# A change to a kernel

A Trainium2 kernel in Tile for eight cores. Each change is traced through the code before it is run; then its result is given, and at the end why.

## The reference

~~~python
import numpy as np
import jax
import jax.numpy as jnp
def _softmax(x, axis=-1):
    return jax.nn.softmax(x, axis=axis)
def _gelu(x):
    return jax.nn.gelu(x, approximate=True)
def _silu(x):
    return jax.nn.silu(x)
def _sigmoid(x):
    return jax.nn.sigmoid(x)
def _layernorm(x, axis=-1, eps=1e-05):
    m = jnp.mean(x, axis=axis, keepdims=True)
    v = jnp.var(x, axis=axis, keepdims=True)
    return (x - m) / jnp.sqrt(v + eps)
def _scatter_add(tgt, idx, src, axis=0):
    return tgt.at[idx].add(src)
def _segment_sum(src, seg, n):
    return jax.ops.segment_sum(src, seg, n)
kernel_name = 'mk_cond_seq_d1_seqx_r2_45b632'
def setup_float32(seed: int=0):
    np.random.seed(seed)
    _w = jnp.asarray
    def _rec_inputs():
        import jax
        import jax.numpy as jnp
        _rk = jax.random.key(0)
        x = -0.0002928 + 1 * jax.random.normal(jax.random.fold_in(_rk, 1), (2, 2048, 512), jnp.float32)
        _lenS = 2048 - jax.random.randint(jax.random.fold_in(_rk, 7), (2,), 0, max(1, 2048 // 4) + 1, jnp.int32)
        _lenS2 = 2048 - jax.random.randint(jax.random.fold_in(_rk, 8), (2,), 0, max(1, 2048 // 4) + 1, jnp.int32)
        cond_1024 = 0.0061147 + 1.02565 * jax.random.normal(jax.random.fold_in(_rk, 11), (2, 512), jnp.float32)
        return (x, cond_1024)
    x, cond_1024 = _rec_inputs()
    def _L0_cond_setup():
        import jax, jax.numpy as jnp
        import numpy as np
        D = 512
        H = 16
        HD = 4 * D
        B, T = (4, 512)
        EPS = 1e-05
        def _layernorm(x, g, b):
            mu = jnp.mean(x, axis=-1, keepdims=True)
            var = jnp.mean(jnp.square(x - mu), axis=-1, keepdims=True)
            return (x - mu) * jax.lax.rsqrt(var + EPS) * g + b
        def _attention(x, Wqkv, Wproj, bproj):
            b, t, c = x.shape
            hd = c // H
            qkv = (x @ Wqkv).reshape(b, t, 3, H, hd).transpose(2, 0, 3, 1, 4)
            q, k, v = (qkv[0], qkv[1], qkv[2])
            scale = hd ** (-0.5)
            scores = jnp.einsum('bhqd,bhkd->bhqk', q, k) * scale
            causal = jnp.tril(jnp.ones((t, t), bool))
            scores = jnp.where(causal, scores, -jnp.inf)
            attn = jax.nn.softmax(scores, axis=-1)
            out = jnp.einsum('bhqk,bhkd->bhqd', attn, v)
            out = out.transpose(0, 2, 1, 3).reshape(b, t, c)
            return out @ Wproj + bproj
        key = jax.random.key(0)
        ks = jax.random.split(key, 12)
        s = 0.02
        return {'x': jax.random.normal(ks[0], (B, T, D), jnp.float32), 'condition': jax.random.normal(ks[1], (B, D), jnp.float32), 'Wqkv': jax.random.normal(ks[2], (D, 3 * D), jnp.float32) * s, 'Wproj': jax.random.normal(ks[3], (D, D), jnp.float32) * s, 'bproj': jnp.zeros((D,), jnp.float32), 'W1': jax.random.normal(ks[4], (D, HD), jnp.float32) * s, 'b1': jnp.zeros((HD,), jnp.float32), 'W2': jax.random.normal(ks[5], (HD, D), jnp.float32) * s, 'b2': jnp.zeros((D,), jnp.float32), 'g1': jnp.ones((D,), jnp.float32), 'be1': jnp.zeros((D,), jnp.float32), 'g2': jnp.ones((D,), jnp.float32), 'be2': jnp.zeros((D,), jnp.float32), 'Wada': jax.random.normal(ks[6], (D, 6 * D), jnp.float32) * s, 'bada': jax.random.normal(ks[7], (6 * D,), jnp.float32) * s}
    _L0_cond_all = _L0_cond_setup()
    _L0_cond_in = {k: v for k, v in _L0_cond_all.items() if k in ('Wqkv', 'Wproj', 'bproj', 'W1', 'b1', 'W2', 'b2', 'g1', 'be1', 'g2', 'be2', 'Wada', 'bada')}
    del _L0_cond_all
    return {'x': x, 'cond_1024': cond_1024, 'L0_cond_Wqkv': _L0_cond_in['Wqkv'], 'L0_cond_Wproj': _L0_cond_in['Wproj'], 'L0_cond_bproj': _L0_cond_in['bproj'], 'L0_cond_W1': _L0_cond_in['W1'], 'L0_cond_b1': _L0_cond_in['b1'], 'L0_cond_W2': _L0_cond_in['W2'], 'L0_cond_b2': _L0_cond_in['b2'], 'L0_cond_g1': _L0_cond_in['g1'], 'L0_cond_be1': _L0_cond_in['be1'], 'L0_cond_g2': _L0_cond_in['g2'], 'L0_cond_be2': _L0_cond_in['be2'], 'L0_cond_Wada': _L0_cond_in['Wada'], 'L0_cond_bada': _L0_cond_in['bada']}
def reference_float32(x, cond_1024, L0_cond_Wqkv, L0_cond_Wproj, L0_cond_bproj, L0_cond_W1, L0_cond_b1, L0_cond_W2, L0_cond_b2, L0_cond_g1, L0_cond_be1, L0_cond_g2, L0_cond_be2, L0_cond_Wada, L0_cond_bada):
    import jax
    import jax.numpy as jnp
    def _L0_cond_ref(x, condition, Wqkv, Wproj, bproj, W1, b1, W2, b2, g1, be1, g2, be2, Wada, bada):
        import jax, jax.numpy as jnp
        import numpy as np
        D = 512
        H = 16
        HD = 4 * D
        B, T = (4, 512)
        EPS = 1e-05
        def _layernorm(x, g, b):
            mu = jnp.mean(x, axis=-1, keepdims=True)
            var = jnp.mean(jnp.square(x - mu), axis=-1, keepdims=True)
            return (x - mu) * jax.lax.rsqrt(var + EPS) * g + b
        def _attention(x, Wqkv, Wproj, bproj):
            b, t, c = x.shape
            hd = c // H
            qkv = (x @ Wqkv).reshape(b, t, 3, H, hd).transpose(2, 0, 3, 1, 4)
            q, k, v = (qkv[0], qkv[1], qkv[2])
            scale = hd ** (-0.5)
            scores = jnp.einsum('bhqd,bhkd->bhqk', q, k) * scale
            causal = jnp.tril(jnp.ones((t, t), bool))
            scores = jnp.where(causal, scores, -jnp.inf)
            attn = jax.nn.softmax(scores, axis=-1)
            out = jnp.einsum('bhqk,bhkd->bhqd', attn, v)
            out = out.transpose(0, 2, 1, 3).reshape(b, t, c)
            return out @ Wproj + bproj
        mod = jax.nn.silu(condition) @ Wada + bada
        sh_a, sc_a, gt_a, sh_m, sc_m, gt_m = jnp.split(mod, 6, axis=1)
        xn = _layernorm(x, g1, be1)
        xm = xn * (1.0 + sc_a[:, None, :]) + sh_a[:, None, :]
        x = x + gt_a[:, None, :] * _attention(xm, Wqkv, Wproj, bproj)
        xn = _layernorm(x, g2, be2)
        xm = xn * (1.0 + sc_m[:, None, :]) + sh_m[:, None, :]
        h = jax.nn.gelu(xm @ W1 + b1, approximate=False)
        x = x + gt_m[:, None, :] * (h @ W2 + b2)
        return x
    x = _L0_cond_ref(x, cond_1024, L0_cond_Wqkv, L0_cond_Wproj, L0_cond_bproj, L0_cond_W1, L0_cond_b1, L0_cond_W2, L0_cond_b2, L0_cond_g1, L0_cond_be1, L0_cond_g2, L0_cond_be2, L0_cond_Wada, L0_cond_bada)
    return x
_drawn_inputs = setup_float32
def setup_float32(seed=0):
    import zlib
    import numpy as np
    out = dict(_drawn_inputs(seed))
    spreads = {'L0_cond_bproj': (0.0, 0.29),
     'L0_cond_b1': (0.0, 0.536),
     'L0_cond_b2': (0.0, 0.315),
     'L0_cond_g1': (1.0, 0.6),
     'L0_cond_be1': (0.0, 0.8),
     'L0_cond_g2': (1.0, 0.6),
     'L0_cond_be2': (0.0, 0.8)}
    factors = {'L0_cond_Wqkv': 3.22, 'L0_cond_Wproj': 3.374, 'L0_cond_bada': 8.0}
    for name, (base, spread) in spreads.items():
        noise = np.random.default_rng([zlib.crc32(name.encode()), seed]).standard_normal(out[name].shape)
        drawn = base * np.exp(spread * noise) if base else spread * noise
        out[name] = jnp.asarray(drawn.astype(out[name].dtype))
    for name, factor in factors.items():
        out[name] = (out[name] * factor).astype(out[name].dtype)
    return out
def setup_inputs():
    return {k: jnp.asarray(v).astype(jnp.bfloat16) for k, v in setup_float32(0).items()}
def reference(**inputs):
    out = reference_float32(**{k: v.astype(jnp.float32) for k, v in inputs.items()})
    return jax.tree.map(lambda v: v.astype(jnp.bfloat16), out)
~~~

## The kernel

This version passes the check below.

~~~python
from contextlib import ExitStack
import concourse.bass as bass
from concourse import mybir
from concourse.kernels.custom_comms.operand import DstId, remote_transfer
from concourse.libnrt import TRN2_NUM_CORES_PER_NODE, PhysicalAddress, get_dma_mask_from_physical, logical_to_physical_core_id
BF = mybir.dt.bfloat16
F32 = mybir.dt.float32
I32 = mybir.dt.int32
ALU = mybir.AluOpType
ACTF = mybir.ActivationFunctionType
ENG = mybir.EngineType
GROUPS = [list(range(8))]
D = 512
T = 2048
SCALE = 32.0 ** -0.5
def input_shard_spec():
    return {"x": (None, None, None)}
def gather_plan(node_parity):
    phys = [logical_to_physical_core_id(lg, node_parity, trn_type="TRN2") for lg in range(TRN2_NUM_CORES_PER_NODE)]
    plan = {}
    for lg, ph in enumerate(phys):
        root = phys[lg - lg % 8]
        plan[ph] = (lg % 8, root, get_dma_mask_from_physical(ph, root))
    arrivals = {}
    for rank, root, mask in plan.values():
        arrivals[root] = arrivals.get(root, 0) + bin(mask).count("1")
    return plan, arrivals
class Lag:
    def __init__(self, n):
        self.n = n
class Filler:
    def __init__(self):
        self.q = []
        self.now = 0
    def add(self, name, gen):
        self.q.append([name, gen, 0])
    def step(self, only=None):
        for e in list(self.q):
            if e[2] > self.now or (only and e[0] != only):
                continue
            try:
                c = next(e[1])
            except StopIteration:
                self.q.remove(e)
                return 0.0
            if isinstance(c, Lag):
                e[2] = self.now + c.n
                return 0.0
            self.q.remove(e)
            self.q.append(e)
            return c
        return None
    def run(self, budget):
        while budget > 0:
            c = self.step()
            if c is None:
                return 0.0
            budget -= c
        return budget
    def flush(self, name=None):
        while self.q and (name is None or any(e[0] == name for e in self.q)):
            if self.step(only=name) is None:
                self.now += 1
def kernel(tc, ins, outs):
    nc = tc.nc
    x, cond = ins["x"], ins["cond_1024"]
    Wqkv, Wproj, bproj = ins["L0_cond_Wqkv"], ins["L0_cond_Wproj"], ins["L0_cond_bproj"]
    W1, b1, W2, b2 = ins["L0_cond_W1"], ins["L0_cond_b1"], ins["L0_cond_W2"], ins["L0_cond_b2"]
    g1, be1, g2, be2 = ins["L0_cond_g1"], ins["L0_cond_be1"], ins["L0_cond_g2"], ins["L0_cond_be2"]
    Wada, bada = ins["L0_cond_Wada"], ins["L0_cond_bada"]
    out = outs[0]
    pid = nc.partition_id()
    bsel = nc.snap(nc.s_assert_within(pid >> 2, 0, 1))
    hg = nc.snap(nc.s_assert_within(pid & 3, 0, 3))
    with ExitStack() as es:
        cst = es.enter_context(tc.sbuf_pool(name="cst", bufs=1))
        wk = es.enter_context(tc.sbuf_pool(name="wk", bufs=2))
        ppool = es.enter_context(tc.sbuf_pool(name="pp", bufs=3))
        ps_av = es.enter_context(tc.psum_pool(name="ps_av", bufs=1))
        ps_g = es.enter_context(tc.psum_pool(name="ps_g", bufs=2))
        rows = cst.tile([24, 128], BF, name="rows")
        r4 = lambda ap: ap.rearrange("(k c) -> k c", c=128)
        xb = cst.tile([128, 16, D], BF, name="xb")
        xv = x.rearrange("b (n p) f -> b p n f", p=128)[bass.ds(bsel, 1)].rearrange("b p n f -> (b p) n f")
        wada = cst.tile([128, 4, 1024], BF, name="wada")
        wadb = cst.tile([128, 4, 2048], BF, name="wadb", tag="big")
        wadav = Wada.rearrange("(k p) n -> p k n", p=128)
        wq = cst.tile([128, 4, 3, 128], BF, name="wq")
        wqv = Wqkv.rearrange("(k p) (j h c) -> p k j h c", p=128, j=3, c=128)
        nc.sync.dma_start(out=wada[:, :, 0:512], in_=wadav[:, :, 0:512])
        nc.scalar.dma_start(out=rows[0:8, :], in_=cond.rearrange("b (k c) -> (b k) c", c=128))
        nc.scalar.dma_start(out=rows[8:16, :], in_=r4(bada[0:1024]))
        nc.scalar.dma_start(out=rows[16:20, :], in_=r4(g1))
        nc.scalar.dma_start(out=rows[20:24, :], in_=r4(be1))
        nc.scalar.preload_act_table_set("natural_log_exp_and_others")
        nc.sync.dma_start(out=xb[:, 0:4, :], in_=xv[:, 0:4, :])
        nc.sync.dma_start(out=wada[:, :, 512:1024], in_=wadav[:, :, 512:1024])
        for j in (1, 0, 2):
            nc.sync.dma_start(out=wq[:, :, j, :], in_=wqv[:, :, j, bass.ds(hg, 1), :].rearrange("p k h c -> p k (h c)"))
        nc.sync.dma_start(out=xb[:, 4:8, :], in_=xv[:, 4:8, :])
        nc.sync.dma_start(out=wadb[:], in_=wadav[:, :, 1024:3072])
        b1r = cst.tile([16, 128], BF, name="b1r")
        nc.sync.dma_start(out=b1r[:], in_=r4(b1))
        vecs = cst.tile([128, 8, D], BF, name="vecs")
        nc.sync.dma_start(out=vecs[:, 0:4, :], in_=bada[1024:3072].rearrange("(o n f) -> o n f", o=1, f=D).broadcast_to([128, 4, D]))
        for c in range(2, 4):
            nc.sync.dma_start(out=xb[:, 4 * c:4 * c + 4, :], in_=xv[:, 4 * c:4 * c + 4, :])
        for i, v in enumerate((bproj, b2, g2, be2)):
            nc.sync.dma_start(out=vecs[:, 4 + i, :], in_=v.rearrange("(o f) -> o f", o=1).broadcast_to([128, D]))
        xr = cst.tile([128, 4, D], BF, name="xr")
        for b in range(2):
            for q in range(4):
                src = x[b].rearrange("(q t s a) f -> s q t a f", q=4, t=4, s=8)[bass.ds(pid, 1)][:, q].rearrange("s t a f -> (s t) a f")
                nc.sync.dma_start(out=xr[64 * b:64 * b + 64, q, :], in_=src)
        wp = cst.tile([128, 4, D], BF, name="wp")
        nc.sync.dma_start(out=wp[:], in_=Wproj.rearrange("(k p) n -> p k n", p=128))
        w1 = cst.tile([128, 4, 2048], BF, name="w1")
        nc.sync.dma_start(out=w1[:], in_=W1.rearrange("(k p) n -> p k n", p=128))
        w2 = cst.tile([128, 16, D], BF, name="w2")
        nc.sync.dma_start(out=w2[:], in_=W2.rearrange("(k p) n -> p k n", p=128))
        ident = cst.tile([128, 128], BF, name="ident")
        nc.gpsimd.memset(ident[:], 0.0)
        nc.gpsimd.affine_select(out=ident[:], in_=ident[:], pattern=[[-1, 128]], compare_op=ALU.not_equal, fill=1.0, base=0, channel_multiplier=1)
        cap = cst.tile([128, 4, 128], BF, name="cap")
        nc.gpsimd.memset(cap[:], 3e38)
        nc.gpsimd.affine_select(out=cap[:], in_=cap[:], pattern=[[0, 4], [1, 128]], compare_op=ALU.is_ge, fill=0.0, base=0, channel_multiplier=-1)
        vv = cst.tile([128, 16, 4, 33], BF, name="vv")
        nc.gpsimd.memset(vv[:, :, :, 32:33], 1.0)
        epsc = cst.tile([128, 1], F32, name="epsc")
        nc.vector.memset(epsc[:], 1e-5)
        zero = cst.tile([128, 512], BF, name="zero")
        nc.vector.memset(zero[:], 0.0)
        es.enter_context(tc.manual_schedule(engines={ENG.PE, ENG.Activation, ENG.DVE, ENG.Pool}))
        warm = ps_g.tile([128, 512], F32, name="warm", tag="g")
        def warm_up(n):
            for _ in range(n):
                nc.tensor.matmul(warm[:], lhsT=zero[:, 0:128], rhs=zero[:], start=True, stop=True)
        def ln_stats(src, st):
            for i, t in enumerate(src):
                nc.vector.bn_stats(st[0][:, i, :], t)
            for i, t in enumerate(src):
                nc.vector.bn_aggr(st[1][:, i, :], st[0][:, i, :])
        def ln_rstd(st):
            nc.scalar.activation(st[2][:], st[1][:, :, 1], ACTF.Ln, bias=epsc[:])
            nc.scalar.activation(st[2][:], st[2][:], ACTF.Exp, scale=-0.5)
        def ln_shift(st):
            nc.vector.scalar_tensor_tensor(st[3][:], st[1][:, :, 0], -1.0, st[2][:], ALU.mult, ALU.mult)
        def ln_tiles(n):
            return [wk.tile([128, n, 6], F32, name=f"st{n}"), wk.tile([128, n, 2], F32, name=f"mv{n}"),
                    wk.tile([128, n], F32, name=f"rs{n}"), wk.tile([128, n], F32, name=f"nm{n}")]
        def normalise(c, st, tiles):
            for i in tiles:
                nc.vector.tensor_scalar(xb[:, 4 * c + i, :], xb[:, 4 * c + i, :], st[2][:, i:i + 1], st[3][:, i:i + 1], op0=ALU.mult, op1=ALU.add)
        def part(st, lo, hi):
            return [t[:, lo:hi] for t in st]
        qT = cst.tile([128, T], BF, name="qT")
        kT = cst.tile([128, T], BF, name="kT")
        warm_up(4)
        tp = ps_g.tile([128, 24], BF, name="tp", tag="g")
        nc.tensor.transpose(tp[:], rows[:], ident[0:24, 0:24])
        warm_up(14)
        cols = cst.tile([128, 24], F32, name="cols")
        nc.vector.tensor_copy(cols[:], tp[:])
        sgm = cst.tile([128, 8], F32, name="sgm")
        nc.vector.tensor_scalar(sgm[:], cols[:, 0:8], -80.0, None, op0=ALU.max)
        nc.scalar.activation(sgm[:], sgm[:], ACTF.Exp, scale=-1.0)
        nc.vector.tensor_scalar(sgm[:], sgm[:], 1.0, None, op0=ALU.add)
        nc.vector.reciprocal(sgm[:], sgm[:])
        sil = cst.tile([128, 2, 4], BF, name="sil")
        nc.vector.tensor_tensor(sil[:].rearrange("p b k -> p (b k)"), cols[:, 0:8], sgm[:], ALU.mult)
        st0 = ln_tiles(4)
        for lo in (0, 2):
            ln_stats([xb[:, lo + i, :] for i in range(2)], part(st0, lo, lo + 2))
            ln_rstd(part(st0, lo, lo + 2))
        for lo in (0, 2):
            ln_shift(part(st0, lo, lo + 2))
            normalise(0, st0, (lo,))
            i = lo + 1
            nc.scalar.activation(xb[:, i, :], xb[:, i, :], ACTF.Identity, scale=st0[2][:, i:i + 1], bias=st0[3][:, i:i + 1])
        mps = ps_g.tile([128, 8, 2], F32, name="mps", tag="g")
        for ct in range(8):
            for k in range(4):
                nc.tensor.matmul(mps[:, ct, :], lhsT=wada[:, k, 128 * ct:128 * ct + 128], rhs=sil[:, :, k], start=(k == 0), stop=(k == 3))
        moda = cst.tile([128, 8], F32, name="moda")
        nc.vector.tensor_tensor(moda[:], mps[:, :, bass.ds(bsel, 1)].rearrange("p c o -> p (c o)"), cols[:, 8:16], ALU.add)
        G1 = cst.tile([128, 4], F32, name="G1")
        S1 = cst.tile([128, 4], F32, name="S1")
        nc.vector.scalar_tensor_tensor(G1[:], moda[:, 4:8], 1.0, cols[:, 16:20], ALU.add, ALU.mult)
        nc.vector.scalar_tensor_tensor(S1[:], moda[:, 4:8], 1.0, cols[:, 20:24], ALU.add, ALU.mult)
        nc.vector.tensor_tensor(S1[:], S1[:], moda[:, 0:4], ALU.add)
        xmT0 = wk.tile([128, 4, 512], BF, name="xmT")
        def modulate(c, dst, ct, t_ps):
            if c < 2 and ct % 2:
                nc.scalar.activation(dst, t_ps, ACTF.Identity, scale=G1[:, ct:ct + 1], bias=S1[:, ct:ct + 1])
            else:
                nc.vector.tensor_scalar(dst, t_ps, G1[:, ct:ct + 1], S1[:, ct:ct + 1], op0=ALU.mult, op1=ALU.add)
        with tc.psum_pool(name="ps_t", bufs=1) as ps_t:
            t4 = [ps_t.tile([128, 512], BF, name=f"t4{ct}") for ct in range(4)]
            for i in range(4):
                for ct in range(4):
                    nc.tensor.transpose(t4[ct][:, 128 * i:128 * i + 128], xb[:, i, 128 * ct:128 * ct + 128], ident[:])
            for ct in range(4):
                modulate(0, xmT0[:, ct, :], ct, t4[ct][:])
        ps_s = es.enter_context(tc.psum_pool(name="ps_s", bufs=1))
        pk = ps_g.tile([128, 512], F32, name="pk", tag="g")
        pq = ps_g.tile([128, 512], F32, name="pq", tag="g")
        for k in range(4):
            nc.tensor.matmul(pk[:], lhsT=wq[:, k, 1, :], rhs=xmT0[:, k, :], start=(k == 0), stop=(k == 3))
            nc.tensor.matmul(pq[:], lhsT=wq[:, k, 0, :], rhs=xmT0[:, k, :], start=(k == 0), stop=(k == 3))
        st1 = ln_tiles(4)
        ln_stats([xb[:, 4 + i, :] for i in range(2)], part(st1, 0, 2))
        nc.scalar.activation(kT[:, 0:512], pk[:], ACTF.Copy)
        nc.vector.tensor_copy(qT[:, 0:512], pq[:])
        ln_rstd(part(st1, 0, 2))
        ln_stats([xb[:, 6 + i, :] for i in range(2)], part(st1, 2, 4))
        ln_shift(part(st1, 0, 2))
        normalise(1, st1, (0, 1))
        def v_proj(c, xmT):
            p = ps_g.tile([128, 4, 128], F32, name="v_ps", tag="g")
            for i in range(4):
                for k in range(4):
                    nc.tensor.matmul(p[:, i, :], lhsT=xmT[:, k, 128 * i:128 * i + 128], rhs=wq[:, k, 2, :], start=(k == 0), stop=(k == 3))
                if i % 2:
                    yield 0.5
            nc.vector.tensor_copy(vv[:, 4 * c:4 * c + 4, :, 0:32], p[:].rearrange("p t (h d) -> p t h d", h=4))
            yield 0.0
        def prep(c):
            st = ln_tiles(4)
            ln_stats([xb[:, 4 * c + i, :] for i in range(2)], part(st, 0, 2))
            yield Lag(1)
            ln_stats([xb[:, 4 * c + i, :] for i in range(2, 4)], part(st, 2, 4))
            yield Lag(1)
            ln_rstd(st)
            yield Lag(1)
            ln_shift(st)
            for i in range(4):
                nc.gpsimd.tensor_scalar(xb[:, 4 * c + i, :], xb[:, 4 * c + i, :], st[2][:, i:i + 1], st[3][:, i:i + 1], op0=ALU.mult, op1=ALU.add)
        def qkv(c):
            xmT = wk.tile([128, 4, 512], BF, name="xmT")
            for ct in range(4):
                t_ps = ps_g.tile([128, 512], BF, name="t_ps", tag="g")
                for i in range(4):
                    nc.tensor.transpose(t_ps[:, 128 * i:128 * i + 128], xb[:, 4 * c + i, 128 * ct:128 * ct + 128], ident[:])
                modulate(c, xmT[:, ct, :], ct, t_ps[:])
                yield 0.3
            for j, dst in ((1, kT), (0, qT)):
                p = ps_g.tile([128, 512], F32, name="qk_ps", tag="g")
                for k in range(4):
                    nc.tensor.matmul(p[:], lhsT=wq[:, k, j, :], rhs=xmT[:, k, :], start=(k == 0), stop=(k == 3))
                    if k % 2:
                        yield 0.5
                if c == 1 and j == 1:
                    nc.scalar.activation(dst[:, 512 * c:512 * c + 512], p[:], ACTF.Copy)
                else:
                    nc.vector.tensor_copy(dst[:, 512 * c:512 * c + 512], p[:])
            yield from v_proj(c, xmT)
        plans = [gather_plan(0), gather_plan(1)]
        n_arms = TRN2_NUM_CORES_PER_NODE if plans[0] == plans[1] else 4 * TRN2_NUM_CORES_PER_NODE
        mod = {}
        def token_mods():
            silr = cst.tile([128, 4, 2, 64], BF, name="silr")
            nc.vector.tensor_copy(silr[:], sil[:].rearrange("p b (k o) -> p k b o", o=1).to_broadcast([128, 4, 2, 64]))
            m = []
            for i in range(4):
                p = ps_g.tile([128, 512], F32, name="m_ps", tag="g")
                for k in range(4):
                    nc.tensor.matmul(p[:], lhsT=silr[:, k].rearrange("p b o -> p (b o)"), rhs=wadb[:, k, 512 * i:512 * i + 512], start=(k == 0), stop=(k == 3))
                    if k % 2:
                        yield 0.55
                t = cst.tile([128, 512], F32 if i != 1 else BF, name=f"mt{i}")
                nc.vector.tensor_tensor(t[:], p[:], vecs[:, i, :], ALU.add)
                m.append(t)
            mod["m"] = m
            tb = ps_g.tile([128, 16], BF, name="tb", tag="g")
            nc.tensor.transpose(tb[:], b1r[:], ident[0:16, 0:16])
            nc.vector.tensor_copy(b1c[:], tb[:])
            yield 0.1
        b1c = cst.tile([128, 16], F32, name="b1c")
        def mods_rest():
            gta, shm, scm, gtm = mod["m"]
            G2 = cst.tile([128, 512], BF, name="G2")
            S2 = cst.tile([128, 512], BF, name="S2")
            gb = cst.tile([128, 512], F32, name="gb")
            nc.gpsimd.tensor_tensor(gb[:], gta[:], vecs[:, 4, :], ALU.mult)
            xg = cst.tile([128, 4, 512], F32, name="xg")
            nc.gpsimd.tensor_tensor(xg[:, 0, :], xr[:, 0, :], gb[:], ALU.add)
            nc.gpsimd.tensor_scalar(scm[:], scm[:], 1.0, None, op0=ALU.add)
            nc.gpsimd.tensor_tensor(G2[:], scm[:], vecs[:, 6, :], ALU.mult)
            nc.gpsimd.tensor_tensor(S2[:], scm[:], vecs[:, 7, :], ALU.mult)
            nc.gpsimd.tensor_tensor(S2[:], S2[:], shm[:], ALU.add)
            gb2 = cst.tile([128, 512], F32, name="gb2")
            nc.gpsimd.tensor_tensor(gb2[:], gtm[:], vecs[:, 5, :], ALU.mult)
            for q in range(1, 4):
                nc.gpsimd.tensor_tensor(xg[:, q, :], xr[:, q, :], gb[:], ALU.add)
            mod.update(gta=gta, gtm=gtm, G2=G2, S2=S2, xg=xg, gb2=gb2)
        oins, ch = {}, {}
        def proj(qb):
            oin = oins[qb]
            t_ps = ps_g.tile([128, 4, 128], BF, name="t_ps", tag="g")
            for t in range(4):
                nc.tensor.transpose(t_ps[:, t, :], oin[:, t, :], ident[:])
            oT = wk.tile([128, 4, 2, 4, 16], BF, name="oT")
            for b in range(2):
                nc.vector.tensor_copy(oT[:, :, b], t_ps[:].rearrange("p t (b h a) -> p b h t a", b=2, h=4)[:, b])
            yield 0.3
            p = ps_g.tile([128, 512], F32, name="pr_ps", tag="g")
            for h in range(4):
                nc.tensor.matmul(p[:], lhsT=oT[:, h].rearrange("p b t a -> p (b t a)"), rhs=wp[:, h, :], start=(h == 0), stop=(h == 3))
                if h % 2:
                    yield 0.55
            x2 = wk.tile([128, 512], F32, name="x2")
            nc.vector.tensor_tensor(x2[:], p[:], mod["gta"][:], ALU.mult)
            nc.vector.tensor_tensor(x2[:], x2[:], mod["xg"][:, qb, :], ALU.add)
            st = ln_tiles(1)
            ln_stats([x2[:]], st)
            yield Lag(1)
            ln_rstd(st)
            yield Lag(1)
            ln_shift(st)
            xn = wk.tile([128, 512], BF, name="xn2")
            nc.vector.tensor_scalar(xn[:], x2[:], st[2][:], st[3][:], op0=ALU.mult, op1=ALU.add)
            nc.vector.tensor_tensor(xn[:], xn[:], mod["G2"][:], ALU.mult)
            nc.vector.tensor_tensor(xn[:], xn[:], mod["S2"][:], ALU.add)
            x2b = wk.tile([128, 512], F32, name="x2b", bufs=3)
            nc.gpsimd.tensor_tensor(x2b[:], x2[:], mod["gb2"][:], ALU.add)
            ch[qb] = dict(xn=xn, x2b=x2b)
            yield Lag(1)
        hsb = []
        def ffn1(qb, half):
            if not hsb:
                hsb.append(cst.tile([128, 2, 16, 128], F32, name="hs01", tag="big"))
            hs = hsb[0][:, half]
            xn = ch[qb]["xn"]
            t_ps = ps_g.tile([128, 4, 128], BF, name="t_ps", tag="g")
            for ct in range(4):
                nc.tensor.transpose(t_ps[:, ct, :], xn[:, 128 * ct:128 * ct + 128], ident[:])
            xT = wk.tile([128, 4, 128], BF, name="xT")
            nc.vector.tensor_copy(xT[:], t_ps[:])
            yield 0.3
            if qb == 3:
                ch[qb]["xT"] = xT
                return
            for g in range(4):
                hp = ps_g.tile([128, 4, 128], F32, name="h_ps", tag="g")
                for i in range(4):
                    ht = 4 * g + i
                    for k in range(4):
                        nc.tensor.matmul(hp[:, i, :], lhsT=w1[:, k, 128 * ht:128 * ht + 128], rhs=xT[:, k, :], start=(k == 0), stop=(k == 3))
                    if i % 2:
                        yield 0.5
                nc.vector.tensor_tensor(hs[:, 4 * g:4 * g + 4, :], hp[:], b1c[:, 4 * g:4 * g + 4].rearrange("p (g o) -> p g o", o=1).to_broadcast([128, 4, 128]), ALU.add)
            yield 0.0
        def send(qb, p):
            y1 = wk.tile([128, 512], F32, name="y1")
            nc.vector.tensor_tensor(y1[:], p[:], mod["gtm"][:], ALU.mult)
            y = wk.tile([128, 512], BF, name="y")
            nc.vector.tensor_tensor(y[:], y1[:], ch[qb]["x2b"][:], ALU.add)
            Y = xb[:, 8 * (qb % 2):8 * (qb % 2) + 8, :]
            with tc.collective(replica_groups=GROUPS, shared_outs=[Y], sems=2) as cc:
                entered = cc.remote_sem_update_broadcast(cc.sems[1]).ins
                for arm in tc.SwitchCoreId([ENG.Pool], n=n_arms):
                    plan, arrivals = plans[arm.node_id_4 & 1]
                    rank, root, mask = plan[arm.pa.phys]
                    to = PhysicalAddress.from_phys(root)
                    cc.remote_dma_fused([remote_transfer(dst_ids=[DstId(rid=to.rid, pnc=to.pnc)], dma_engine_mask=mask,
                                                         remote_sem=cc.sems[0].sem, src=y[:], dst=Y[:, rank, :])])
                    if rank == 0:
                        cc.wait_inc(cc.sems[0], arrivals[root], acquire=[Y])
                cc.wait_inc(cc.sems[1], entered.remote_sem_inc(), acquire=[Y])
            for b in range(2):
                for t in range(4):
                    nc.sync.dma_start(out=out[b].rearrange("(q t s a) f -> q t a s f", q=4, t=4, s=8)[qb, t], in_=Y[64 * b + 16 * t:64 * b + 16 * t + 16])
        def w2_part(p, hT, ks):
            for k in ks:
                nc.tensor.matmul(p[:], lhsT=hT[:, k, :], rhs=w2[:, k, :], start=(k == 0), stop=(k == 15))
        def ffn2(qb, hT):
            p = ps_g.tile([128, 512], F32, name="y_ps", tag="g")
            for k in range(0, 16, 2):
                w2_part(p, hT, (k, k + 1))
                yield 0.5
            send(qb, p)
            yield 0.0
        units = [(qb, j) for qb in range(4) for j in range(4 * qb + 4)]
        s_all = ps_s.tile([128, 4, 512], F32, name="s_all", tag="s")
        Ps, avs = {}, {}
        def qk(u):
            qb, j = units[u]
            q0 = max(0, 128 * (j - 4 * qb))
            for h in range(4):
                nc.tensor.matmul(s_all[:, h, q0:512], lhsT=kT[32 * h:32 * h + 32, 128 * j:128 * j + 128],
                                 rhs=qT[32 * h:32 * h + 32, 512 * qb + q0:512 * qb + 512], start=True, stop=True,
                                 tile_position=(32 * h, 0))
        def exp(u):
            qb, j = units[u]
            q0 = max(0, 128 * (j - 4 * qb))
            P = ppool.tile([128, 4, 512], BF, name="P")
            Ps[u] = P
            nc.scalar.activation(P[:, :, q0:512], s_all[:, :, q0:512], ACTF.Exp, scale=SCALE)
        def mask(u):
            qb, j = units[u]
            q0 = 128 * (j - 4 * qb)
            P = Ps[u]
            if q0 >= 0:
                nc.vector.tensor_tensor(P[:, :, q0:q0 + 128], P[:, :, q0:q0 + 128], cap[:], ALU.min)
        def pv(u):
            qb, j = units[u]
            d = j - 4 * qb
            if j == 0:
                avs[qb] = [ps_av.tile([128, 2, 4, 33], F32, name=f"av{i}", tag=f"av{i}") for i in range(2)]
            P = Ps.pop(u)
            for i in range(max(d, 0), 4):
                for h in range(4):
                    nc.tensor.matmul(avs[qb][i // 2][:, i % 2, h, :], lhsT=P[:, h, 128 * i:128 * i + 128], rhs=vv[:, j, h, :],
                                     start=(j == 0 and i % 2 == 0 and h == 0), stop=(d == i), skip_group_check=True)
        def finish_block(qb):
            av = avs.pop(qb)
            o = wk.tile([128, 4, 4, 32], BF, name="o")
            for i in range(2):
                rc = wk.tile([128, 2, 4, 1], F32, name="rc")
                nc.vector.reciprocal(rc[:], av[i][:, :, :, 32:33])
                nc.vector.tensor_tensor(o[:, 2 * i:2 * i + 2], av[i][:, :, :, 0:32], rc[:].to_broadcast([128, 2, 4, 32]), ALU.mult)
            oin = wk.tile([128, 4, 128], BF, name="oin")
            with tc.collective(replica_groups=GROUPS, shared_outs=[oin[:]], sems=1) as cc:
                inc = cc.remote_dma_broadcast_einops(oin[:], o[:].rearrange("p t h d -> p t (h d)"), remote_sem=cc.sems[0],
                                                     rearrange="R (S a) t c -> S (R a) t c")
                cc.wait_inc(cc.sems[0], inc, acquire=[oin[:]])
            oins[qb] = oin
        hT01 = cst.tile([128, 2, 16, 128], BF, name="hT01")
        def gelu(dst, src):
            nc.scalar.activation(dst.rearrange("p b c -> p (b c)"), src.rearrange("p b c -> p (b c)"), ACTF.Gelu)
        def chain(*gens):
            for g in gens:
                yield from g
        F = Filler()
        hT01 = []
        def gelu0():
            hT01.append(wk.tile([128, 2, 16, 128], BF, name="hT01", bufs=1))
            gelu(hT01[0][:, 0], hsb[0][:, 0])
            nc.scalar.preload_act_table_set("natural_log_exp_and_others")
            F.add("y", chain(rest(2), ffn2(0, hT01[0][:, 0])))
            yield 0.0
        def rest(n):
            yield Lag(n)
        def wait_for(qb):
            while qb not in oins:
                yield Lag(1)
            if qb == 0:
                mods_rest()
            yield Lag(1)
        fill = 0.0
        qk(0)
        for _ in v_proj(0, xmT0):
            pass
        F.add("q", qkv(1))
        F.add("p", chain(prep(2), prep(3)))
        tail_of_f = chain(token_mods(), wait_for(0), proj(0), ffn1(0, 0), gelu0(), wait_for(1), proj(1), ffn1(1, 1), wait_for(2), proj(2), ffn1(2, 0))
        for u in range(len(units)):
            qb, j = units[u]
            F.now = u
            last = u + 1 == len(units)
            exp(u)
            if u == 0:
                ln_rstd(part(st1, 2, 4))
                ln_shift(part(st1, 2, 4))
                normalise(1, st1, (2, 3))
            if u:
                pv(u - 1)
                if units[u - 1][0] != qb:
                    finish_block(qb - 1)
            w = (512 - max(0, 128 * (j - 4 * qb))) / 512
            fill = F.run(fill + (1.45 * w if qb else 1.7))
            mask(u)
            if not last:
                if units[u + 1][0] != qb:
                    F.flush("q")
                    F.now = u
                    if qb < 2:
                        F.add("q", qkv(qb + 2))
                    if qb == 0:
                        F.add("f", tail_of_f)
                qk(u + 1)
        pv(len(units) - 1)
        finish_block(3)
        F.flush("f")
        hT2, hT3 = hT01[0][:, 0], hT01[0][:, 1]
        gelu(hT3, hsb[0][:, 1])
        F.flush()
        p1 = ps_g.tile([128, 512], F32, name="y_ps", tag="g")
        w2_part(p1, hT3, range(0, 12))
        gelu(hT2, hsb[0][:, 0])
        nc.scalar.preload_act_table_set("natural_log_exp_and_others")
        pr = proj(3)
        for _ in range(4):
            next(pr)
        w2_part(p1, hT3, range(12, 16))
        p2 = ps_g.tile([128, 512], F32, name="y_ps", tag="g")
        w2_part(p2, hT2, range(16))
        send(1, p1)
        for _ in pr:
            pass
        for _ in ffn1(3, 1):
            pass
        send(2, p2)
        xT = ch[3]["xT"]
        p3 = ps_av.tile([128, 512], F32, name="y3", tag="av0")
        def w1_part(g):
            hp = ps_g.tile([128, 4, 128], F32, name="h_ps", tag="g")
            for i in range(4):
                ht = 4 * g + i
                for k in range(4):
                    nc.tensor.matmul(hp[:, i, :], lhsT=w1[:, k, 128 * ht:128 * ht + 128], rhs=xT[:, k, :], start=(k == 0), stop=(k == 3))
            for i in range(4):
                ht = 4 * g + i
                nc.scalar.activation(hT3[:, ht, :], hp[:, i, :], ACTF.Gelu, bias=b1c[:, ht:ht + 1])
        w1_part(0)
        w1_part(1)
        for g in range(4):
            w2_part(p3, hT3, range(4 * g, 4 * g + 4))
            if g < 2:
                w1_part(g + 2)
        send(3, p3)
~~~

## The check

Each version is built for the chip and then run in the instruction-level simulator with its race detector on. The run must end, and the outputs must be finite and agree with the reference within bounds. A version can fail by a data race, a semaphore race, a deadlock, NaN or inf, wrong values, a read of memory that it has not written, or a refusal by the build. The simulator fills memory that was never written with NaN and refuses most reads of bytes that still belong to an earlier tile. Tile gives a tile its slot at its first write; tiles of one tag take their slots in the order in which the code first writes them, while other ready work may be reordered; a deadlock over slots is found when the kernel is built. The race detector takes semaphore waits and drains, with what follows from them, as order. Queue order serves between TensorE's matmuls and transposes, except in the row-tile case below; on another engine it does not order a compute instruction's write after an earlier compute instruction's read, whatever the distance. It also counts as data races, when nothing orders them, two engines on one PSUM bank and 32-partition quadrant, reads included; two matmuls from different row tiles of one tiling mode into one bank and quadrant; and two Pool instructions in which different Q7 cores both read or both write the same 16 partitions, the cores being counted from each operand's start partition. A wait on an engine's compute instruction covers its earlier compute instructions. Most reads of SBUF or PSUM bytes last written under another tensor's name are refused, padding included.

## Change 1, to the kernel above

~~~diff
--- before.py
+++ after.py
@@ -350,35 +350,42 @@
                         yield 0.5
                 nc.vector.tensor_tensor(hs[:, 4 * g:4 * g + 4, :], hp[:], b1c[:, 4 * g:4 * g + 4].rearrange("p (g o) -> p g o", o=1).to_broadcast([128, 4, 128]), ALU.add)
             yield 0.0
-        def send(qb, p):
-            y1 = wk.tile([128, 512], F32, name="y1")
-            nc.vector.tensor_tensor(y1[:], p[:], mod["gtm"][:], ALU.mult)
-            y = wk.tile([128, 512], BF, name="y")
-            nc.vector.tensor_tensor(y[:], y1[:], ch[qb]["x2b"][:], ALU.add)
+        def send(qb, ps):
+            n = len(ps)
+            w = D // n
             Y = xb[:, 8 * (qb % 2):8 * (qb % 2) + 8, :]
-            with tc.collective(replica_groups=GROUPS, shared_outs=[Y], sems=2) as cc:
-                entered = cc.remote_sem_update_broadcast(cc.sems[1]).ins
-                for arm in tc.SwitchCoreId([ENG.Pool], n=n_arms):
-                    plan, arrivals = plans[arm.node_id_4 & 1]
-                    rank, root, mask = plan[arm.pa.phys]
-                    to = PhysicalAddress.from_phys(root)
-                    cc.remote_dma_fused([remote_transfer(dst_ids=[DstId(rid=to.rid, pnc=to.pnc)], dma_engine_mask=mask,
-                                                         remote_sem=cc.sems[0].sem, src=y[:], dst=Y[:, rank, :])])
-                    if rank == 0:
-                        cc.wait_inc(cc.sems[0], arrivals[root], acquire=[Y])
-                cc.wait_inc(cc.sems[1], entered.remote_sem_inc(), acquire=[Y])
-            for b in range(2):
-                for t in range(4):
-                    nc.sync.dma_start(out=out[b].rearrange("(q t s a) f -> q t a s f", q=4, t=4, s=8)[qb, t], in_=Y[64 * b + 16 * t:64 * b + 16 * t + 16])
-        def w2_part(p, hT, ks):
+            ov = [out[b].rearrange("(q t s a) f -> q t a s f", q=4, t=4, s=8)[qb] for b in range(2)]
+            with tc.collective(replica_groups=GROUPS, shared_outs=[Y], sems=1 + n) as cc:
+                entered = cc.remote_sem_update_broadcast(cc.sems[n]).ins
+                for i, p in enumerate(ps):
+                    c = slice(w * i, w * i + w)
+                    y1 = wk.tile([128, 512], F32, name="y1")
+                    nc.vector.tensor_tensor(y1[:, c], p[:, 0:w], mod["gtm"][:, c], ALU.mult)
+                    y = wk.tile([128, w], BF, name=f"y{n}", bufs=2 * n)
+                    nc.vector.tensor_tensor(y[:], y1[:, c], ch[qb]["x2b"][:, c], ALU.add)
+                    for arm in tc.SwitchCoreId([ENG.Pool], n=n_arms):
+                        plan, arrivals = plans[arm.node_id_4 & 1]
+                        rank, root, mask = plan[arm.pa.phys]
+                        to = PhysicalAddress.from_phys(root)
+                        cc.remote_dma_fused([remote_transfer(dst_ids=[DstId(rid=to.rid, pnc=to.pnc)], dma_engine_mask=mask,
+                                                             remote_sem=cc.sems[i].sem, src=y[:], dst=Y[:, rank, c])])
+                        if rank == 0:
+                            cc.wait_inc(cc.sems[i], arrivals[root], acquire=[Y[:, :, c]])
+                    if i == 0:
+                        cc.wait_inc(cc.sems[n], entered.remote_sem_inc(), acquire=[Y])
+                    for b in range(2):
+                        for t in range(4):
+                            eng = nc.scalar if n > 1 and b else nc.sync
+                            eng.dma_start(out=ov[b][t, :, :, c], in_=Y[64 * b + 16 * t:64 * b + 16 * t + 16, :, c])
+        def w2_part(p, hT, ks, c=slice(0, D)):
             for k in ks:
-                nc.tensor.matmul(p[:], lhsT=hT[:, k, :], rhs=w2[:, k, :], start=(k == 0), stop=(k == 15))
+                nc.tensor.matmul(p, lhsT=hT[:, k, :], rhs=w2[:, k, c], start=(k == 0), stop=(k == 15))
         def ffn2(qb, hT):
             p = ps_g.tile([128, 512], F32, name="y_ps", tag="g")
             for k in range(0, 16, 2):
-                w2_part(p, hT, (k, k + 1))
+                w2_part(p[:], hT, (k, k + 1))
                 yield 0.5
-            send(qb, p)
+            send(qb, [p])
             yield 0.0
         units = [(qb, j) for qb in range(4) for j in range(4 * qb + 4)]
         s_all = ps_s.tile([128, 4, 512], F32, name="s_all", tag="s")
@@ -433,12 +440,13 @@
                 yield from g
         F = Filler()
         hT01 = []
-        def gelu0():
+        def gelu01():
             hT01.append(wk.tile([128, 2, 16, 128], BF, name="hT01", bufs=1))
-            gelu(hT01[0][:, 0], hsb[0][:, 0])
+            for i in range(2):
+                gelu(hT01[0][:, i], hsb[0][:, i])
             nc.scalar.preload_act_table_set("natural_log_exp_and_others")
-            F.add("y", chain(rest(2), ffn2(0, hT01[0][:, 0])))
-            yield 0.0
+            F.add("y", chain(rest(2), ffn2(0, hT01[0][:, 0]), ffn2(1, hT01[0][:, 1])))
+            yield -4.0
         def rest(n):
             yield Lag(n)
         def wait_for(qb):
@@ -452,8 +460,8 @@
         for _ in v_proj(0, xmT0):
             pass
         F.add("q", qkv(1))
-        F.add("p", chain(prep(2), prep(3)))
-        tail_of_f = chain(token_mods(), wait_for(0), proj(0), ffn1(0, 0), gelu0(), wait_for(1), proj(1), ffn1(1, 1), wait_for(2), proj(2), ffn1(2, 0))
+        F.add("p", chain(rest(4), prep(2), prep(3)))
+        F.add("f", chain(token_mods(), wait_for(0), proj(0), ffn1(0, 0), wait_for(1), proj(1), ffn1(1, 1), gelu01(), wait_for(2), proj(2), ffn1(2, 0)))
         for u in range(len(units)):
             qb, j = units[u]
             F.now = u
@@ -468,7 +476,7 @@
                 if units[u - 1][0] != qb:
                     finish_block(qb - 1)
             w = (512 - max(0, 128 * (j - 4 * qb))) / 512
-            fill = F.run(fill + (1.45 * w if qb else 1.7))
+            fill = F.run(fill + (1.35 * w if qb else 2.5))
             mask(u)
             if not last:
                 if units[u + 1][0] != qb:
@@ -476,33 +484,25 @@
                     F.now = u
                     if qb < 2:
                         F.add("q", qkv(qb + 2))
-                    if qb == 0:
-                        F.add("f", tail_of_f)
                 qk(u + 1)
         pv(len(units) - 1)
         finish_block(3)
-        F.flush("f")
         hT2, hT3 = hT01[0][:, 0], hT01[0][:, 1]
-        gelu(hT3, hsb[0][:, 1])
         F.flush()
-        p1 = ps_g.tile([128, 512], F32, name="y_ps", tag="g")
-        w2_part(p1, hT3, range(0, 12))
         gelu(hT2, hsb[0][:, 0])
         nc.scalar.preload_act_table_set("natural_log_exp_and_others")
         pr = proj(3)
         for _ in range(4):
             next(pr)
-        w2_part(p1, hT3, range(12, 16))
         p2 = ps_g.tile([128, 512], F32, name="y_ps", tag="g")
-        w2_part(p2, hT2, range(16))
-        send(1, p1)
+        w2_part(p2[:], hT2, range(16))
         for _ in pr:
             pass
         for _ in ffn1(3, 1):
             pass
-        send(2, p2)
+        send(2, [p2])
         xT = ch[3]["xT"]
-        p3 = ps_av.tile([128, 512], F32, name="y3", tag="av0")
+        p3 = [ps_av.tile([128, 256], F32, name=f"y3{i}", tag=f"av{i}") for i in range(2)]
         def w1_part(g):
             hp = ps_g.tile([128, 4, 128], F32, name="h_ps", tag="g")
             for i in range(4):
@@ -514,8 +514,12 @@
                 nc.scalar.activation(hT3[:, ht, :], hp[:, i, :], ACTF.Gelu, bias=b1c[:, ht:ht + 1])
         w1_part(0)
         w1_part(1)
-        for g in range(4):
-            w2_part(p3, hT3, range(4 * g, 4 * g + 4))
-            if g < 2:
-                w1_part(g + 2)
+        lo, hi = slice(0, 256), slice(256, 512)
+        w2_part(p3[0][:], hT3, range(0, 4), lo)
+        w1_part(2)
+        w2_part(p3[0][:], hT3, range(4, 8), lo)
+        w1_part(3)
+        w2_part(p3[1][:], hT3, range(0, 8), hi)
+        w2_part(p3[0][:], hT3, range(8, 16), lo)
+        w2_part(p3[1][:], hT3, range(8, 16), hi)
         send(3, p3)
~~~

### Trace

1. The hunks, in order.
 - `send(qb, ps)`: takes a list of PSUM tiles, column slices of width `w = D // n`, `1 + n` semaphores, and `y` tiles named `f"y{n}"`. The DVE work and the output DMAs move inside the collective.
 - `w2_part`: takes an access pattern and a column slice of `w2`.
 - `gelu01`: both Gelu halves of `hs01` into `hT01`, then a `y` chain of `ffn2(0)` and `ffn2(1)`; yields -4.0.
 - `F.add("p", ...)`: gains `rest(4)` in front of `prep(2)`. `F.add("f", ...)` moves ahead of the loop.
 - Budget per unit: 2.5 in block 0, 1.35·w later.
 - Tail: the block-1 work is removed, and `p3` becomes two 256-column tiles on tags `av0` and `av1`.

2. `send`, semaphores. For n = 1 the data semaphore is `cc.sems[0]` and the entry one `cc.sems[1]`, as before. For n = 2 the data semaphores are 0 and 1, and entry is 2. Can one wait be met by the other half's increments? No: each transfer uses `cc.sems[i].sem` and its wait uses `cc.sems[i]`. On rank 0, `acquire=[Y]` at i = 0 precedes the arrival of the high half, but the DMAs that follow read only `[:, c]` with c = 0:256. The high half is read after `cc.wait_inc(cc.sems[1], arrivals[root], ...)`.

3. `send`, tags. With n = 1, `name=f"y{n}"` is "y1", the name of the F32 scratch too. The two then share a tag of two slots, sized to the larger, 2048 bytes. Can that hang? In one send the scratch takes one slot and `y` the other; the scratch is last read by the instruction that writes `y`, and `y` by its transfer. The next send needs both slots only after those reads, all earlier in the code. With n = 2, four `y2` slots of 512 bytes replace the old two of 1024, so space does not grow. Whether the collective accepts DVE work within it is decided by lines not printed.

4. `p3`. The `av` tiles hold 2·4·33·4 = 1056 bytes and each `p3` tile 1024, each padded to one bank, so the two accumulations sit in different banks. `p3[0]` runs k = 0..3, 4..7, 8..15 and `p3[1]` 0..7, 8..15; each has `start` at k = 0 only. The Trainium skill's PSUM page makes a start clear a whole bank on the quadrants written; with separate banks neither group clears the other. `hT3` columns 0..7 are written by `w1_part(0)` and `(1)`, 8..15 by `(2)` and `(3)`, all ahead of their reads.

5. Tag `g`, two slots. Can three generators each hold a tile over a yield? In block 0, `q` holds `qk_ps` or `v_ps` and `f` holds `m_ps`, which makes two; `p` uses no PSUM. `y` appears after `gelu01`, in block 3, when `q` has ended, so `f` plus `y` is two. By block 3 `q` has been flushed and only `f` and `y` remain. No third holder appears.

6. `Y` for `send(1)` is `xb[:, 8:16, :]`, which `qkv(3)` transposes. `qkv(3)` costs about 4.2 in block 2's budget and is flushed at its end, while `y` must first finish eight `ffn2(0)` steps. The WAR on `xb` is visible in code order, so this one is sound.

7. `rest(4)`. `prep(2)` normalises `xb[:, 8:12]` in place; `qkv(2)` transposes it. Only code order makes the transposes see normalised rows. Does the delay preserve that order? The trips of the filler follow.
 - u = 0, list [q, p, f], budget 2.5: q 0.3; p yields `Lag(4)`, so its time is 0 + 4 = 4; then f 0.55, q 0.3, f 0.55, q 0.3, f 0.55, leaving -0.05.
 - u = 1, budget 2.45: three steps each of q and f, leaving -0.5.
 - u = 2, budget 2.0: two each, leaving -0.1.
 - u = 3, budget 2.4: q finishes `v_proj`; f finishes `token_mods` and enters `wait_for(0)` with `Lag(1)`, time 4; q ends. `F.flush("q")` has nothing to run, `F.now` stays 3, and `F.add("q", qkv(2))` gives [p, f, q] with q's time 0.
 - u = 4, budget 1.35: `finish_block(0)` has set `oins[0]`. p leaves `rest`, issues `ln_stats` for rows 8 and 9 and yields `Lag(1)`, time 5. f runs `mods_rest()` and lags to 5. The only eligible entry is q: four steps of 0.3 transpose all of `xb[:, 8..11]`, then one 0.5 step starts the K matmul.
 - u = 5: p takes the second stats. u = 6: `ln_rstd`. u = 7: `ln_shift` and the four `nc.gpsimd.tensor_scalar` writes.

8. So all 16 transposes of chunk 2 are issued at u = 4, three units before the normalisation. Could anything still hold them back? `qkv` has no test for `prep`, and dependencies follow code order: the transpose is a reader before the write, so the Pool write waits for it, not the reverse. Before the change p began at u = 0 and wrote at u = 3, ahead of `qkv(2)`; the delay of 4 removes exactly that margin.

9. The bytes read are written (the load of x), ordered by the load's semaphore, and finite. So no race, unwritten read or NaN follows, only q, k and v of tokens 1024..1535 computed from raw x. `prep(3)` starts at u = 7 and writes at u = 10, before `qkv(3)` is added at u = 11, so chunk 3 is right.

10. Is the error large enough? Raw x is drawn with mean near 0 and spread 1, so per token the skipped layer norm is a mean of about 1/√512 = 0.044 and a scale error of about 0.031, some 5% of each row. `Wqkv` is multiplied by 3.22, giving q and k entries near 2 and scores with spread of several units. A 5% error in both q and k moves scores by a few tenths and weights by tens of percent for those queries. Later queries see the wrong keys and values as well. The gated attention then adds to the output. The bound itself is not printed.

11. Weighing: the order fault is certain on every schedule, since it lies in the instruction order that the Python loop emits. The semaphore split, banks and slots hold up. The remaining doubt is whether the bound is loose enough to hide roughly normal raw x. The forecast is finite outputs that differ too far from the reference.

Verdict before the run: it gives wrong values (chance of passing: 14 in 100).

### Result

The version gave wrong values.

~~~text
AssertionError: relative error 5.489473e-02 > 2e-2
assert 0.054894732218359416 < 0.02
~~~

## Trying a fix

Steps 7 and 8 found it: `rest(4)` puts the transposes of `qkv(2)` ahead of the normalisation of `xb[:, 8:12]`. The relative error 5.489473e-02 against 2e-2 is step 10's. Block 0 has four units and `prep(2)` needs all four, so the delay must go.

~~~diff
--- before.py
+++ after.py
@@ -461,5 +461,5 @@
             pass
         F.add("q", qkv(1))
-        F.add("p", chain(rest(4), prep(2), prep(3)))
+        F.add("p", chain(prep(2), prep(3)))
         F.add("f", chain(token_mods(), wait_for(0), proj(0), ffn1(0, 0), wait_for(1), proj(1), ffn1(1, 1), gelu01(), wait_for(2), proj(2), ffn1(2, 0)))
         for u in range(len(units)):
~~~

`prep(2)` now steps at u = 0, 1, 2 and 3, each with a positive budget, and writes its rows before `qkv(2)` is added. `prep(3)` writes at u = 6, before u = 11. Its yields cost 0.0, so the turns of q and f stay the same and no PSUM holder is added. The failing run ended without race or deadlock; the remaining risk is a second numerical fault hidden beneath the first, such as one in the split last `send`. Chance of passing: 93 in 100.

The patched version passed the check.

The run confirms the cure: with `rest(4)` gone, `prep(2)` writes at u = 3, before `qkv(2)` exists, and no second numerical fault shows. It was not run on a chip. The patch gives up the delay of `prep(2)` and `prep(3)`; the rest of the change stays. "`prep(2)` needs all four, so the delay must go" is too strong. With `rest(1)` the four writes would be emitted at u = 4, still ahead of the transposes, since `p` stands before `q` in the filler's list (traced, not run). A test in `qkv(c)` that its chunk is prepared is another place for a cure. Without such a test the order still rests on the filler's turns.

## Why change 1 failed

Tile takes dependencies from code order, so a read emitted before an in-place write reads the old bytes, and the write waits for it. `qkv(c)` has no test that its chunk was prepared. Before the change only the filler's turns protected it: `prep(2)` began at u = 0 and wrote at u = 3, one unit before the transposes at u = 4.

The rule comes from the code. A chip would compute the same wrong values, since the emitted program itself reads too early (not run).

The trace in hindsight. The forecast was right. Steps 7 and 8 decided it; their budgets recount to -0.05, -0.5, -0.1 and 0, and the transposes do fall at u = 4.

One phrase in step 8 is false: the delay "removes exactly that margin". The earlier write at u = 3 led the read at u = 4 by one unit. A delay of 4 puts the write at u = 7, three units late.

Step 3's shared tag rested on a guess about how the name sets it, and step 6 on a cost estimate. The patched version keeps both pieces of code and passes, which does not prove either argument.

The result settles step 10's open bound, exceeded about 2.7 times. It also settles step 3's doubt: the build accepted vector work inside the collective.

To carry over. When a change delays a generator that rewrites a buffer in place, replay the filler's budgets and lags and check that every consumer that needs the new values is still emitted after the rewrite. A dependency tracker that follows code order keeps a too-early read as it stands.
